# A change to a kernel

A Trainium2 kernel in raw Bass. Each change is traced through the code before it is run; then its result is given, and at the end why.

## The inputs

From the reference program:

~~~python
kernel_name = 'mk_recurrent_d2_jaxref_r8_9d55b3'
~~~

The reference program's inputs, by name, type and shape:

~~~text
L0_attn_x: float32 [1, 2048, 128]
L0_attn_W: float32 [256, 128]
L0_ffn_conv_w: float32 [128, 128, 3]
L0_ffn_conv_b: float32 [128]
L0_ffn_wqkv: float32 [384, 128]
L0_ffn_bqkv: float32 [384]
L0_ffn_wo: float32 [128, 128]
L0_ffn_bo: float32 [128]
L0_ffn_ln1_g: float32 [128]
L0_ffn_ln1_b: float32 [128]
L0_ffn_gate_w: float32 [128, 8]
L0_ffn_gate_b: float32 [8]
L0_ffn_w1: float32 [8, 128, 512]
L0_ffn_b1: float32 [8, 512]
L0_ffn_w2: float32 [8, 512, 128]
L0_ffn_b2: float32 [8, 128]
L0_ffn_ln2_g: float32 [128]
L0_ffn_ln2_b: float32 [128]
L1_attn_w_norm: float32 [128]
L1_attn_W_in: float32 [512, 128]
L1_attn_W_dt: float32 [256, 256]
L1_attn_b_dt: float32 [256]
L1_attn_W_out: float32 [128, 256]
L1_ffn_Wr: float32 [128, 16]
L1_ffn_br: float32 [16]
L1_ffn_W1: float32 [16, 128, 512]
L1_ffn_W3: float32 [16, 128, 512]
L1_ffn_W2: float32 [16, 512, 128]
L1_ffn_gamma: float32 [16, 128]
L1_ffn_beta: float32 [16, 128]
~~~

## The kernel

This version passes the check below. Parts that the changes do not touch are left out, as marked.

~~~python
from contextlib import ExitStack
import concourse.bass as bass
from concourse import mybir
ALU = mybir.AluOpType
ACT = mybir.ActivationFunctionType
AX = mybir.AxisListType
F32 = mybir.dt.float32
BF16 = mybir.dt.bfloat16
U32 = mybir.dt.uint32
P = 128
N = 2048
T = N // P
CH = 512
C = N // CH
TC = CH // P
EPS = 1e-5
H = 16
DH = P // H
PARTS = 3
# ... lines 20 to 24 left out
VROW = DH + 1
VW = 32
QUADS = P // VW
BLOCKS = C * H
STEPS = TC * BLOCKS
LEAD = 8
SLOTS = 3
EARLY = 3
# ... lines 33 to 41 stand in the diff
for _name, _w in (("ident", P), ("conv", 3 * P), ("qkv", 3 * P), ("gru", 2 * P),
                  ("wo", P), ("gate", E0), ("wr", E1), ("win", 2 * INNER), ("wdt", 2 * INNER),
# ... lines 44 to 48 left out
COLS = {}
_at = 0
for _name, _w in (("conv_b", 1), ("bq", 1), ("bk", 1), ("b1", E0 * FT), ("b_dt", 2), ("w_norm", 1),
                  ("ln1_g", 1), ("ln1_b", 1), ("token", T), ("spare", NT), ("bo", 1)):
    COLS[_name] = (_at, _at + _w)
    _at += _w
COLS_W = _at
# ... lines 56 to 62 stand in the diff
W_ALL = 3 * F1
PICK = 32
class Chain:
    def __init__(self, eng, sem):
        self.eng, self.sem, self.base, self.n = eng, sem, 0, 0
    def did(self, ins):
        ins.then_inc(self.sem, 1)
        self.n += 1
    def settle(self):
        self.eng.wait_ge(self.sem, self.base + self.n)
    def step(self, ins):
        self.did(ins)
        self.settle()
    def total(self):
        return self.base + self.n
    def at(self, count):
        self.base, self.n = count, 0
class Order:
    def __init__(self, *steps):
        self.at = {step: i + 1 for i, step in enumerate(steps)}
        self.total = len(steps)
    def n(self, step, c):
        return self.at[step, c]
class Steps:
    def __init__(self, **steps):
        self.banks, self.before, at = steps, {}, 0
        for name, n in steps.items():
            self.before[name] = at
            at += n
        self.total = at
    def n(self, step, c=None):
        return self.before[step] + (self.banks[step] if c is None else c + 1)
def bank_of(n):
    return (n - 1) % 8
def build(nc, x, mats, cols, rows, b2, gains, pick, tri, ones, w1, w2, w_all, out):
    with ExitStack() as ctx:
        def sb(name, shape, dt=F32):
            return ctx.enter_context(nc.sbuf_tensor(name, shape, dt))
# ... lines 101 to 108 stand in the diff
        big = sb("big", [P, E1 * W_ALL])
        q_all = big[:, 0:H * N // 2].bitcast(BF16).rearrange("p (h n) -> p h n", h=H)
        k_all = big[:, H * N // 2:H * N // 2 + H * KEYS // 2].bitcast(BF16).rearrange("p (h n) -> p h n", h=H)
# ... lines 112 to 116 left out
        late = sb("late", [P, N])
        gate_c = late
        ones_row = sb("ones_row", [1, P])
        v_cols = sb("v_cols", [P, T * H * VROW + VW])
        V = v_cols[:, 0:T * H * VROW].rearrange("p (t h w) -> p t h w", t=T, h=H)
        o_sum = sb("o_sum", [P, 2, CH])
# ... lines 123 to 125 left out
        col_sb = sb("col_sb", [P, COLS_W])
# ... lines 127 to 141 left out
        m_turned = sb("m_turned", [P, 2, VW], BF16)
        zeros = sb("zeros", [P, TC])
# ... lines 144 to 150 stand in the diff
        gate_p = sb("gate_p", [P, T, E0])
        gate_rest = sb("gate_rest", [P, T, E0])
# ... lines 153 to 158 left out
        xn2 = xn
# ... lines 160 to 163 left out
        lam = [tmpT, ctx_sb[:, :, :].rearrange("p t d -> p (t d)")]
        z_tmp = [w1_buf[:, 0, :], w1_buf[:, 1, :], w2_buf[:, 0, :], w2_buf[:, 1, :]]
# ... lines 166 to 171 left out
        rp, place = (route[:, i * T * E1:(i + 1) * T * E1].rearrange("p (t e) -> p t e", t=T) for i in range(2))
        tot, upto = (route[:, i * T * E1:(i + 1) * T * E1].rearrange("p (e t) -> p e t", t=T) for i in range(2, 4))
# ... lines 174 to 179 stand in the diff
        hot_w = late[:, N // 2:N // 2 + T * 2 * E1].rearrange("p (t e) -> p t e", t=T)
        hot_wT = ctx_sb[0:2 * E1, :, :].rearrange("p t d -> p (t d)")
# ... lines 182 to 184 left out
        end = sb("end", [P, E1])
        pos = sb("pos", [P, 2, T])
# ... lines 187 to 209 stand in the diff
        m_dram = nc.dram_tensor("m_dram", [BLOCKS, P, VW], BF16, kind="Internal").ap()
        o_dram = nc.dram_tensor("o_dram", [C, P, H, CH], F32, kind="Internal").ap()
# ... lines 212 to 214 left out
        def col(name, i=0):
            return col_sb[:, COLS[name][0] + i:COLS[name][0] + i + 1]
        def row(name):
            return row_sb[:, ROWS[name][0]:ROWS[name][1]]
        ident = mat("ident")
# ... lines 220 to 224 left out
        cols_in = sem("cols_in")
# ... lines 226 to 228 left out
        pool_chain = sem("pool_chain")
# ... lines 230 to 257 left out
        pv_done = sem("pv_done")
# ... lines 259 to 282 left out
        h_dve = sem("h_dve")
        p_mm = sem("p_mm")
# ... lines 285 to 291 stand in the diff
        rms_inv = sem("rms_inv")
        h_norm = sem("h_norm")
        h_norm_pool = sem("h_norm_pool")
        route_exp = sem("route_exp")
        mask_set = sem("mask_set")
# ... lines 297 to 308 stand in the diff
        g_mm = sem("g_mm")
        g_act = sem("g_act")
        g_dve = sem("g_dve")
        gt_mm = sem("gt_mm")
        gt_act = sem("gt_act")
        yt_mm = sem("yt_mm")
        yt_dve = sem("yt_dve")
# ... lines 316 to 323 stand in the diff
        hot_act = sem("hot_act")
        shift_mm = sem("shift_mm")
# ... lines 326 to 343 left out
        POST_MM = Steps(O=C, Y=C, G=1, p=C, s=2)
        P_BANKS, S_BANKS = (1, 2, 3, 7), (6, 0)
        POST_ACT = Steps(Y=C, p=C, s=2)
# ... lines 347 to 355 stand in the diff
            return b // H, b % H
        def key_tile(s, r):
# ... lines 358 to 371 left out
        def load_chunk(eng, qc, p):
            a = (0, 0, 0, 1, 1, 1, 2)[p]
            at = slice(qc * CH, (qc + 1) * CH)
            for g in range(2):
                rows_of = slice(g * GROUP + p * DH, g * GROUP + (p + 1) * DH)
                eng.dma_start(q_all[rows_of, :, at], parts_dram[0, a, :, at].rearrange("(h d) n -> d h n", h=H))\
                    .then_inc(chunk_in, 16)
# ... lines 379 to 385 stand in the diff
            for c in range(C):
                sp.dma_start(x_sb[:, c * TC:(c + 1) * TC, :], xv[:, c * TC:(c + 1) * TC, :]).then_inc(x_in[c], 16)
# ... lines 388 to 396 left out
            sp.wait_ge(proj_act, PROJ.n("K", C - 1))
# ... lines 398 to 463 left out
            for k in range(4):
                w = E1 * W_ALL // 4
                sp.dma_start(big[:, k * w:(k + 1) * w], w_all[:, k * w:(k + 1) * w]).then_inc(wall_in, 16)
            for e in range(2, E0, 2):
                for par in range(2):
                    sp.wait_ge(h_mm, C * FT * (e + par - 1))
# ... lines 470 to 491 stand in the diff
            for c in range(C):
                for k, y in enumerate((y1, y2)):
                    at = k * N + c * CH
                    sp.dma_start(y[:, c * TC:(c + 1) * TC, :],
                                 yt_dram[at:at + CH, :].rearrange("(t p) d -> p t d", p=P)).then_inc(rows_back[c], 16)
# ... lines 497 to 502 left out
        def _(pool):
            ch = Chain(pool, pool_chain)
            nc.gpsimd.memset(xnT[:, 0:1], 0.0).then_inc(edges_set, 1)
            pool.wait_ge(edges_set, 1)
            nc.gpsimd.memset(xnT[:, N + 1:N + 2], 0.0).then_inc(edges_set, 1)
# ... lines 508 to 512 left out
            ch.step(nc.gpsimd.memset(v_cols[:, T * H * VROW:T * H * VROW + VW], 0.0))
            nc.gpsimd.memset(ones_row[:, :], 1.0).then_inc(consts_set, 1)
# ... lines 515 to 532 stand in the diff
                ch.step(nc.gpsimd.tensor_tensor(sT[:, at], sT[:, at], sig_h[:, at], ALU.add))
                nc.gpsimd.tensor_tensor(sT[:, at], sT[:, at], gate_z[:, at], ALU.mult).then_inc(gru_mix, 1)
            def split_maxima(b):
# ... lines 536 to 547 left out
                nc.gpsimd.tensor_tensor(m_cols[:, 2 * TC:3 * TC], m_rest[:, :], zeros[:, :], ALU.add).then_inc(mp_ready, 1)
# ... lines 549 to 567 left out
            for b in range(BLOCKS):
# ... lines 569 to 580 left out
                if b > H and b % H == 12:
# ... lines 582 to 612 stand in the diff
            act.dma_start(mat_sb[:, P:MATS_1], mats[:, P:MATS_1]).then_inc(mats_in, 16)
            act.dma_start(col_sb[:, :], cols[:, :]).then_inc(cols_in, 16)
# ... lines 615 to 621 left out
            nc.scalar.copy(ident_bf[:, :], ident).then_inc(identb_set, 1)
            def copy_turned(c):
# ... lines 624 to 627 left out
                nc.scalar.copy(xnT[:, 1 + c * CH:1 + (c + 1) * CH], PS[:, bank_of(n), :]).then_inc(proj_act, 1)
# ... lines 629 to 774 left out
            for c in range(C):
                act.wait_ge(second_mm, SECOND_MM.n("B", c))
                nc.scalar.activation(hT[:, c * CH:(c + 1) * CH], PS[:, bank_of(SECOND_MM.n("B", c)), :], ACT.Copy,
                                     scale=col("w_norm")).then_inc(second_act, 1)
            for j in range(2):
                for c in range(C):
                    n = SECOND_MM.n("UW"[j], c)
                    act.wait_ge(second_mm, n)
                    nc.scalar.activation(u[j][:, c * CH:(c + 1) * CH], PS[:, bank_of(n), :], ACT.Silu)\
                        .then_inc(second_act, 1)
            for j in range(2):
                for c in range(C):
                    n = SECOND_MM.n("M", j * C + c)
                    act.wait_ge(second_mm, n)
                    if j:
                        act.wait_ge(te_set, 1)
                    nc.scalar.activation(lam[j][:, c * CH:(c + 1) * CH], PS[:, bank_of(n), :], ACT.Sigmoid,
                                         bias=col("b_dt", j)).then_inc(second_act, 1)
            act.wait_ge(pos_set, 1)
            act.wait_ge(hot_w_set, 2)
            for j in range(2):
                for c in range(C):
# ... lines 797 to 845 stand in the diff
            act.wait_ge(yt_mm, NT)
            act.wait_ge(g_mm, NT)
            for c in range(C):
                act.wait_ge(shift_mm, c + 1)
                nc.scalar.copy(chunk_shift(c), PS[:, C + c, :].rearrange("p (t d) -> p t d", t=TC)).then_inc(shift_act, 1)
# ... lines 851 to 855 left out
        def _(dve):
# ... lines 857 to 1031 left out
            v.tensor_tensor(rp[:, :, :], PS[:, bank_of(SECOND_MM.n("L")), 0:T * E1].rearrange("p (t e) -> p t e", e=E1),
                            row("br").unsqueeze(1).broadcast_to([P, T, E1]), ALU.add).then_inc(second_dve, 1)
# ... lines 1034 to 1052 left out
                ch.did(v.tensor_tensor(hot[:, k, :, :], row("iota")[:, 0:E1].unsqueeze(1).broadcast_to([P, T, E1]),
                                       over_e(top_f[:, k, :]), ALU.is_equal))
# ... lines 1055 to 1063 left out
            ch.step(v.tensor_scalar(te_thr[:, :], row("iota")[:, 0:T], float(P), None, ALU.mult))
# ... lines 1065 to 1075 left out
            v.tensor_tensor(place[:, :, :], upto[:, :, :].rearrange("p e t -> p t e"), kb[:, 0, :, :],
                            ALU.add).then_inc(second_dve, 1)
            dve.wait_ge(second_dve, SECOND_DVE.n("K"))
# ... lines 1079 to 1108 stand in the diff
                v.tensor_tensor(chunk(s1, c), PS[:, bank_of(n), :].rearrange("p (t d) -> p t d", t=TC),
# ... lines 1110 to 1177 stand in the diff
                dve.wait_ge(shift_act, c + 1)
                g1, g2 = (PS[:, 2 * c:2 * c + 2, :].rearrange("p b (i w) -> p (b i) w", i=2)[:, :, i * P:(i + 1) * P]
# ... lines 1180 to 1184 left out
                v.tensor_tensor(chunk(y1, c), chunk(y1, c), chunk_shift(c), ALU.add).then_inc(mixed, 1)
            for c in range(C):
                dve.wait_ge(silu1, c + 1)
                ch.step(v.tensor_tensor(chunk(y1, c), chunk(y1, c), chunk(s1, c), ALU.mult))
                v.tensor_tensor(chunk(x_sb, c), chunk(x_sb, c), chunk(y1, c), ALU.add).then_inc(done, 1)
        @block.tensor
        def _(pe):
            pe.wait_ge(ident_in, 16)
            def transposes(c):
                def mms(bank):
                    for i in range(TC):
                        pe.wait_ge(xn_ready, c * TC + i + 1)
                        last = pe.transpose(bank[:, i * P:(i + 1) * P], xn[:, c * TC + i, :], ident)
                    return last
                return mms
            def conv(c):
                def mms(bank):
                    pe.wait_ge(proj_act, PROJ.n("T", min(c + 1, C - 1)))
                    for k in range(3):
                        last = pe.matmul(bank, mat("conv")[:, k * P:(k + 1) * P], xnT[:, c * CH + k:c * CH + k + CH],
# ... lines 1205 to 1210 left out
            def values(c):
                def mms(bank):
                    pe.matmul(bank, ones_row[:, :], row("bv")[0:1, :], start=True, stop=False)
                    for i in range(TC):
                        t = c * TC + i
                        last = pe.matmul(bank[:, i * P:(i + 1) * P], xcT[:, t * P:(t + 1) * P],
# ... lines 1217 to 1219 left out
            def first(step, c, mms):
# ... lines 1221 to 1319 left out
            def fill(step, c, mms):
                mms(PS[:, bank_of(POST_MM.n(step, c)), :]).then_inc(post_mm, 1)
# ... lines 1322 to 1346 left out
                fill("Y", c, turn_tiles(lambda i: x1[:, c * TC + i, :]))
# ... lines 1348 to 1376 left out
            def fill(step, c, mms):
                mms(PS[:, bank_of(SUM_MM.n(step, c)), :]).then_inc(sum_mm, 1)
            def turn_sum(c):
                pe.wait_ge(r_dve, c + 1)
                fill("R", c, turn_tiles(lambda i: ctxT[:, (c * TC + i) * P:(c * TC + i + 1) * P]))
# ... lines 1382 to 1396 left out
            for c in range(C):
                def mms(bank):
                    for i in range(TC):
                        last = pe.transpose(bank[0:E0, i * P:(i + 1) * P], gate_p[:, c * TC + i, :], ident)
# ... lines 1401 to 1404 left out
            for c in range(2):
                def mms(bank):
                    for i in range(2 * TC):
                        last = pe.transpose(bank[0:PARTS * PICK, i * P // 2:(i + 1) * P // 2].bitcast(BF16),
# ... lines 1409 to 1424 left out
            def fill(step, c, mms):
                mms(PS[:, bank_of(SECOND_MM.n(step, c)), :]).then_inc(second_mm, 1)
            pe.wait_ge(sum_act, C)
            pe.wait_ge(sum_dve, C)
            def logits(c):
                pe.wait_ge(second_act, SECOND_ACT.n("A", c))
                for t in range(c * TC, (c + 1) * TC):
                    last = pe.matmul(PS[:, bank_of(SECOND_MM.n("L")), t * E1:(t + 1) * E1], xn2T[:, t * P:(t + 1) * P],
# ... lines 1433 to 1436 left out
                fill("A", c, turn_tiles(lambda i: xn2[:, c * TC + i, :]))
# ... lines 1438 to 1445 left out
                fill("B", c, turn_tiles(lambda i: hN[:, c * TC + i, :]))
            def from_h(part, c):
                return lambda bank: pe.matmul(bank, mat("win")[:, part * P:(part + 1) * P],
                                              hT[:, c * CH:(c + 1) * CH], start=True, stop=True)
# ... lines 1450 to 1460 left out
            for c in range(C):
                if c == C - 1:
                    pe.wait_ge(second_act, SECOND_ACT.n("U", 0))
                fill("W", c, from_h(1, c))
            for j in range(2):
                for c in range(C):
                    def mms(bank):
                        for i in range(2):
                            at = (i * 2 + j) * P
                            last = pe.matmul(bank, mat("wdt")[:, at:at + P], u[i][:, c * CH:(c + 1) * CH],
# ... lines 1471 to 1473 left out
                    if j == 0:
                        pe.wait_ge(second_act, SECOND_ACT.n("W", c))
# ... lines 1476 to 1485 stand in the diff
                        at = slice((c * TC + i) * P, (c * TC + i + 1) * P)
                        for j in range(2):
# ... lines 1488 to 1552 stand in the diff
            pe.wait_ge(g_dve, NT)
            for c in range(C):
                for i in range(TC):
                    mm = pe.transpose(PS[0:2 * E1, c, i * P:(i + 1) * P], hot_w[:, c * TC + i, :], ident)
                mm.then_inc(hot_mm, 1)
            pe.wait_ge(yt_dve, NT)
            pe.wait_ge(xt_act, NT)
            for c in range(C):
                pe.wait_ge(hot_act, c + 1)
                for i in range(TC):
                    at = slice((c * TC + i) * P, (c * TC + i + 1) * P)
                    mm = pe.matmul(PS[:, C + c, i * P:(i + 1) * P], hot_wT[:, at], gains_sb[:, 2 * P:3 * P],
                                   start=True, stop=True)
                mm.then_inc(shift_mm, 1)
# ... lines 1567 to 1572 left out
def kernel(**inputs):
# ... lines 1574 to 1588 left out
    cols = {"conv_b": g["L0_ffn_conv_b"][:, None], "bq": bqkv[0][:, None], "bk": bqkv[1][:, None],
# ... lines 1590 to 1592 left out
            "token": np.arange(N, dtype=np.float32).reshape(T, P).T,
# ... lines 1594 to 1600 stand in the diff
    w_all = np.concatenate([g["L1_ffn_W1"], g["L1_ffn_W3"], tiles(g["L1_ffn_W2"])], axis=2)
    pick = np.zeros((PARTS, PICK, E0, P), np.uint16)
# ... lines 1603 to 1627 left out
~~~

## The check

Each version is built for the chip and then run in the instruction-level simulator with its race detector on. The run must end, and the outputs must be finite and agree with the reference within bounds. A version can fail by a data race, a semaphore race, a deadlock, NaN or inf, wrong values, a read of memory that it has not written, or a refusal by the build. The simulator fills memory that was never written with NaN and refuses most reads of bytes that still belong to an earlier tile.

## Change 1, to the kernel above

~~~diff
--- before.py
+++ after.py
@@ -33,9 +33,10 @@
 E0, F0 = 8, 512
 E1, F1 = 16, 512
 FT = F0 // P
-LOOP = 8
-NT = LOOP * -(-((2 * N + (P - 1) * E1) // P) // LOOP)
-ROW_W = P + 2
+NT = 16 * -(-((2 * N + (P - 1) * E1) // P) // 16)
+GROUPS = [*(range(i, i + 4) for i in range(0, NT - 4, 4)), range(NT - 4, NT - 2), range(NT - 2, NT - 1),
+          range(NT - 1, NT)]
+XT, RING = 4, 16
 INNER = 2 * P
 MATS = {}
 _at = 0
@@ -56,7 +57,7 @@
 ROWS = {}
 _at = 0
 for _name, _w in (("bv", CH), ("ln2_g", P), ("ln2_b", P),
-                  ("gate_b", E0), ("br", E1), ("iota", NT)):
+                  ("gate_b", E0), ("br", E1), ("iota", P)):
     ROWS[_name] = (_at, _at + _w)
     _at += _w
 ROWS_W = _at
@@ -101,8 +102,7 @@
         def sem(name):
             return ctx.enter_context(nc.semaphore(name))
         x_sb = sb("x_sb", [P, T, P])
-        xn_rows = sb("xn_rows", [P, T, ROW_W])
-        xn = xn_rows[:, :, 0:P]
+        xn = sb("xn", [P, T, P])
         xnT = sb("xnT", [P, N + 2])
         sT = sb("sT", [P, N])
         xcT = sb("xcT", [P, N])
@@ -144,7 +144,7 @@
         den = sb("den", [P, QUADS, CH // 8])
         probs = [ctx_sb[:, :, :].rearrange("p t d -> p (t d)").rearrange("p (s q) -> p s q", s=TC),
                  xnT[:, 0:N].rearrange("p (s q) -> p s q", s=TC),
-                 xn_rows[:, :, :].rearrange("p t d -> p (t d)")[:, 0:N].rearrange("p (s q) -> p s q", s=TC)]
+                 xn[:, :, :].rearrange("p t d -> p (t d)").rearrange("p (s q) -> p s q", s=TC)]
         ctxT = tmpT
         x1 = xn
         x1T = xnT[:, 0:N]
@@ -174,6 +174,15 @@
         rs = sb("rs", [P, T])
         top = sb("top", [P, T, 8])
         top_i = sb("top_i", [P, T, 8], U32)
+        near_i, far_i = (gate_rest[:, :, :].rearrange("p t e -> p (t e)")[:, i * 2 * T:(i + 1) * 2 * T].bitcast(U32)
+                         .rearrange("p (k t) -> p k t", k=2) for i in range(2))
+        slots = den[:, :, :].rearrange("p a q -> p (a q)")
+        found, slot_f = slots[:, 0:2 * NT], slots[:, 2 * NT:3 * NT]
+        near, far = (slots[:, at:at + 2 * T].rearrange("p (k t) -> p k t", k=2) for at in (3 * NT, 3 * NT + 2 * T))
+        in_tile = v_cols[:, 0:T * P].bitcast(BF16).rearrange("p (k t r) -> p k t r", k=2, t=T)
+        of_tile = [a.bitcast(BF16).rearrange("p (t n) -> p t n", t=T) for a in (
+            late[:, 0:T * NT], o_sum[:, :, :].rearrange("p a q -> p (a q)")[:, 0:T * NT])]
+        dest, token = (gate_p[:, :, :].rearrange("p t e -> p (t e)")[:, i * NT:(i + 1) * NT].bitcast(U32) for i in range(2))
         top_f = sb("top_f", [P, 2, T])
         wgt = sb("wgt", [P, 2, T])
         hot = w2_buf[:, 0, :].rearrange("p (k t e) -> p k t e", k=2, t=T)
@@ -187,23 +196,18 @@
         pos_i = sb("pos_i", [P, 2, T], U32)
         te_thr = sb("te_thr", [P, T])
         te = sb("te", [P, NT])
-        other = sb("other", [P, 4])
-        dest_f = sb("dest_f", [P, NT])
-        dest = sb("dest", [P, LOOP], U32)
         te_i = sb("te_i", [1, NT], U32)
         te_cmp = hN[:, 0:NT * E1 // P, :].rearrange("p a b -> p (a b)").rearrange("p (t e) -> p t e", e=E1)
-        xt = late[:, 0:4 * ROW_W].rearrange("p (s w) -> p s w", s=4)
+        xt = late[:, 0:XT * P].rearrange("p (s w) -> p s w", s=XT)
         xtT = w1_buf[:, 1, :].rearrange("p (s d) -> p s d", s=4)
         hid = v_cols[:, 0:2 * CH].rearrange("p (s f) -> p s f", s=2)
         hidT = w2_buf
-        y_ring = xnT[:, 0:LOOP * P].rearrange("p (s d) -> p s d", s=LOOP)
-        y_mom = sb("y_mom", [P, LOOP, 2])
-        y_st = sb("y_st", [P, LOOP, 6])
-        y_rstd = sb("y_rstd", [P, LOOP])
-        FILL = NT // 4
+        y_ring = xnT[:, 0:RING * P].rearrange("p (s d) -> p s d", s=RING)
+        y_mom = sb("y_mom", [P, RING, 2])
+        y_st = sb("y_st", [P, RING, 6])
+        y_rstd = sb("y_rstd", [P, RING])
         spare = col_sb[:, COLS["spare"][0]:COLS["spare"][1]]
-        empty = v_cols[:, 0:FILL * ROW_W].rearrange("p (n w) -> p n w", w=ROW_W)
-        xg_dram = nc.dram_tensor("xg_dram", [NT * P, ROW_W], F32, kind="Internal").ap()
+        xn_dram = nc.dram_tensor("xn_dram", [N, P], F32, kind="Internal").ap()
         yt_dram = nc.dram_tensor("yt_dram", [3 * N + NT * P, P], F32, kind="Internal").ap()
         PS = ctx.enter_context(nc.psum_tensor("PS", [P, 8, CH], F32))
         parts_dram = nc.dram_tensor("parts_dram", [2, PARTS, P, N], BF16, kind="Internal").ap()
@@ -285,7 +289,11 @@
         y_mm = sem("y_mm")
         r_dve = sem("r_dve")
         wall_in = sem("wall_in")
-        zero_out = sem("zero_out")
+        xn_out = sem("xn_out")
+        near_set = sem("near_set")
+        in_tile_set = sem("in_tile_set")
+        of_tile_set = sem("of_tile_set")
+        token_set = sem("token_set")
         norm3 = sem("norm3")
         rms_sum = sem("rms_sum")
         rms_root = sem("rms_root")
@@ -297,12 +305,13 @@
         pos_set = sem("pos_set")
         hot_w_set = sem("hot_w_set")
         te_set = sem("te_set")
-        scattered = sem("scattered")
         second_mm = sem("second_mm")
         second_act = sem("second_act")
         second_dve = sem("second_dve")
-        z_used = sem("z_used")
+        z0_used = sem("z0_used")
+        z1_used = sem("z1_used")
         s_gated = sem("s_gated")
+        lam_scan = sem("lam_scan")
         xt_in = [sem(f"xt_in{i}") for i in range(4)]
         xt_mm = sem("xt_mm")
         xt_act = sem("xt_act")
@@ -316,8 +325,6 @@
         y_var = sem("y_var")
         y_std = sem("y_std")
         y_norm = sem("y_norm")
-        other_set = sem("other_set")
-        dest_set = sem("dest_set")
         y_out = sem("y_out")
         rows_back = [sem(f"rows_back{c}") for c in range(C)]
         hot_mm = sem("hot_mm")
@@ -347,9 +354,9 @@
         POST_DVE = Steps(O=C, G=1)
         HB, PB = 4, 6
         SUM_MM = Steps(R=C, S=C)
-        SECOND_MM = Steps(A=C, L=1, B=C, U=C, K=1, W=C, M=2 * C, Z=2 * C, Y=C)
+        SECOND_MM = Steps(A=C, L=1, B=C, U=C, K=1, W=C, M=2 * C, R=1, Z=2 * C, Y=C)
         SECOND_ACT = Steps(A=C, B=C, U=C, W=C, M=2 * C, Z=2 * C)
-        SECOND_DVE = Steps(L=1, K=1, Y=C)
+        SECOND_DVE = Steps(L=1, K=1, R=1, Y=C)
         H1B, H3B, GB, XB, YB = 0, 2, 4, 5, 6
         SB, MB, PVB = 0, SLOTS, SLOTS + 4
         def block_of(b):
@@ -379,7 +386,8 @@
         def chunk_shift(c):
             return big[:, c * CH:(c + 1) * CH].rearrange("p (t d) -> p t d", t=TC)
         def z_memory_free(eng):
-            eng.wait_ge(z_used, 2 * C)
+            eng.wait_ge(z0_used, C)
+            eng.wait_ge(z1_used, C)
         @block.sync
         def _(sp):
             xv = x.rearrange("(t p) d -> p t d", p=P)
@@ -470,22 +478,10 @@
                     sp.dma_start(w1_buf[:, par, :], w1[e + par]).then_inc(w1_in[par], 16)
                     sp.wait_ge(y_mm, C * FT * (e + par - 1))
                     sp.dma_start(w2_buf[:, par, :], w2[e + par]).then_inc(w2_in[par], 16)
-            sp.wait_ge(scattered, 16 * 2 * T)
-            def load_tile(n, k):
-                sp.dma_start(xt[:, k, :], xg_dram[bass.ds(n * P, P), :]).then_inc(xt_in[k], 16)
-            for k in range(4):
-                load_tile(k, k)
-            for k in range(4):
-                sp.wait_ge(xt_mm, k + 1)
-                sp.wait_ge(dest_set, k + 1)
-                load_tile(4 + k, k)
-            with sp.Fori(1, NT // LOOP) as b:
-                for half in range(2):
-                    for k in range(4):
-                        n = LOOP * b + 4 * half + k
-                        sp.wait_ge(xt_mm, n - 3)
-                        sp.wait_ge(dest_set, n - 3)
-                        load_tile(n, k)
+            for c in range(C):
+                sp.wait_ge(norm3, (c + 1) * TC)
+                sp.dma_start(xn_dram.rearrange("(t p) d -> p t d", p=P)[:, c * TC:(c + 1) * TC, :],
+                             xn2[:, c * TC:(c + 1) * TC, :]).then_inc(xn_out, 16)
             z_memory_free(sp)
             sp.wait_ge(s_gated, C)
             sp.wait_ge(y_out, 16 * NT)
@@ -515,18 +511,6 @@
             pool.wait_ge(consts_set, 2)
             ch.step(nc.gpsimd.memset(reset[:, :, :], 1.0))
             ch.step(nc.gpsimd.memset(reset[:, :, 0:1], 0.0))
-            def clear_slots():
-                pool.wait_ge(pv_done, STEPS)
-                ch.step(nc.gpsimd.memset(empty[:, :, :], 0.0))
-                pool.wait_ge(cols_in, 16)
-                ch.step(nc.gpsimd.memset(empty[:, :, P + 1:P + 2], -1.0))
-                for k in range(NT // FILL):
-                    if k > 0:
-                        pool.wait_ge(zero_out, 16 * k)
-                    ch.step(nc.gpsimd.tensor_copy(empty[:, :, P:P + 1],
-                                                  spare[:, k * FILL:(k + 1) * FILL].unsqueeze(2)))
-                    pool.dma_start(xg_dram.rearrange("(n p) d -> p n d", p=P)[:, k * FILL:(k + 1) * FILL, :],
-                                   empty[:, :, :]).then_inc(zero_out, 16)
             def mix_gates(c):
                 at = slice(c * CH, (c + 1) * CH)
                 pool.wait_ge(gates_set, 2 * (c + 1))
@@ -582,31 +566,39 @@
                     scale_sum(b // H - 1)
             sum_quads(C - 1)
             scale_sum(C - 1)
-            clear_slots()
-            pool_total = ch.total()
             pool.wait_ge(rms_inv, 1)
             pool.wait_ge(norm3, T)
             for t in range(T // 2, T):
                 nc.gpsimd.tensor_scalar(hN[:, t, :], xn2[:, t, :], rms[:, t:t + 1], None, ALU.mult)\
                     .then_inc(h_norm_pool, 1)
-            pool.wait_ge(zero_out, 16 * (NT // FILL))
-            pool.wait_ge(pos_set, 1)
-            for t in range(T):
-                for k in range(2):
-                    pool.indirect_dma_start(xg_dram[:, :], bass.IndirectOffsetOnAxis(ap=pos_i[:, k, t:t + 1], axis=0),
-                                            xn_rows[:, t, :], None).then_inc(scattered, 16)
-            def scatter_outputs(b, half):
-                pool.wait_ge(y_norm, b + 1)
-                ch.did(pool.nop())
-                for k in range(4 * half, 4 * half + 4):
-                    pool.indirect_dma_start(yt_dram[:, :], bass.IndirectOffsetOnAxis(ap=dest[:, k:k + 1], axis=0),
-                                            y_ring[:, k, :], None).then_inc(y_out, 16)
-            scatter_outputs(0, 0)
-            scatter_outputs(1, 1)
-            with pool.Fori(1, NT // LOOP) as b:
-                for half in range(2):
-                    scatter_outputs(2 * b + half, half)
-            pool.wait_ge(pool_chain, pool_total + NT // 4)
+            pool.wait_ge(near_set, 1)
+            nc.gpsimd.tensor_tensor(in_tile[:, 1, :, :], row("iota").unsqueeze(1).broadcast_to([P, T, P]),
+                                    near[:, 1, :].unsqueeze(2).broadcast_to([P, T, P]), ALU.is_equal)\
+                .then_inc(in_tile_set, 1)
+            pool.wait_ge(lam_scan, 1)
+            for c in range(C):
+                pool.wait_ge(second_act, SECOND_ACT.n("Z", c))
+                nc.gpsimd.tensor_tensor(lam[0][:, c * CH:(c + 1) * CH], lam[0][:, c * CH:(c + 1) * CH], z_tmp[c],
+                                        ALU.mult).then_inc(z0_used, 1)
+            def gather_slots(n):
+                if n >= XT:
+                    pool.wait_ge(xt_mm, n - XT + 1)
+                pool.indirect_dma_start(xt[:, n % XT, :], None, xn_dram[:, :],
+                                        bass.IndirectOffsetOnAxis(ap=token[:, n:n + 1], axis=0))\
+                    .then_inc(xt_in[n % XT], 16)
+            def scatter_outputs(i):
+                pool.wait_ge(y_norm, i + 1)
+                for n in GROUPS[i]:
+                    pool.indirect_dma_start(yt_dram[:, :], bass.IndirectOffsetOnAxis(ap=dest[:, n:n + 1], axis=0),
+                                            y_ring[:, n % RING, :], None).then_inc(y_out, 16)
+            pool.wait_ge(xn_out, 16 * C)
+            pool.wait_ge(token_set, 1)
+            for n in range(NT):
+                gather_slots(n)
+                if n >= 15 and n % 4 == 3:
+                    scatter_outputs((n - 15) // 4)
+            for i in range((NT - 12) // 4, len(GROUPS)):
+                scatter_outputs(i)
         @block.scalar
         def _(act):
             act.dma_start(ident, mats[:, 0:P]).then_inc(ident_in, 16)
@@ -797,49 +789,40 @@
                     n = SECOND_MM.n("Z", j * C + c)
                     act.wait_ge(second_mm, n)
                     if j:
-                        act.wait_ge(z_used, c + 1)
+                        act.wait_ge(z0_used, c + 1)
                     nc.scalar.activation(z_tmp[c], PS[:, bank_of(n), :], ACT.Silu).then_inc(second_act, 1)
-            def copy_slots(n, k):
+            def copy_slots(n):
                 act.wait_ge(xt_mm, n + 1)
-                if not (isinstance(n, int) and n < 4):
+                if n >= XT:
                     act.wait_ge(g_mm, n - 3)
-                nc.scalar.copy(xtT[:, k % 4, :], PS[:, XB, 0:P]).then_inc(xt_act, 1)
-            def gate_slots(n, k):
+                nc.scalar.copy(xtT[:, n % 4, :], PS[:, XB, 0:P]).then_inc(xt_act, 1)
+            def gate_slots(n):
                 act.wait_ge(g_mm, n + 1)
-                if not (isinstance(n, int) and n < 2):
+                if n >= 2:
                     act.wait_ge(gt_mm, n - 1)
-                nc.scalar.activation(hid[:, k % 2, :], PS[:, H1B + k % 2, :], ACT.Silu).then_inc(g_act, 1)
-            def copy_hidden(n, k):
+                nc.scalar.activation(hid[:, n % 2, :], PS[:, H1B + n % 2, :], ACT.Silu).then_inc(g_act, 1)
+            def copy_hidden(n):
                 act.wait_ge(gt_mm, n + 1)
-                if not (isinstance(n, int) and n < 2):
+                if n >= 2:
                     act.wait_ge(yt_mm, n - 1)
-                nc.scalar.copy(hidT[:, k % 2, :], PS[:, GB, :]).then_inc(gt_act, 1)
-            def roots(b, half):
-                act.wait_ge(y_var, b + 1)
-                at = slice(4 * half, 4 * half + 4)
+                nc.scalar.copy(hidT[:, n % 2, :], PS[:, GB, :]).then_inc(gt_act, 1)
+            def roots(i):
+                act.wait_ge(y_var, i + 1)
+                at = slice(GROUPS[i][0] % RING, GROUPS[i][-1] % RING + 1)
                 nc.scalar.activation(y_rstd[:, at], y_rstd[:, at], ACT.Sqrt).then_inc(y_std, 1)
-            def experts_act(b, first, last):
-                for k in range(LOOP):
-                    n = LOOP * b + k
-                    if not (last and k == LOOP - 1):
-                        gate_slots(n + 1, k + 1)
-                    copy_hidden(n, k)
-                    if not (last and k >= LOOP - 3):
-                        copy_slots(n + 3, k + 3)
-                    if k == 1 and not first:
-                        roots(2 * b - 1, 1)
-                    if k == 5:
-                        roots(2 * b, 0)
             z_memory_free(act)
-            copy_slots(0, 0)
-            copy_slots(1, 1)
-            copy_slots(2, 2)
-            gate_slots(0, 0)
-            experts_act(0, True, False)
-            with act.Fori(1, NT // LOOP - 1) as b:
-                experts_act(b, False, False)
-            experts_act(NT // LOOP - 1, False, True)
-            roots(NT // 4 - 1, 1)
+            for n in range(3):
+                copy_slots(n)
+            gate_slots(0)
+            for n in range(NT):
+                if n + 1 < NT:
+                    gate_slots(n + 1)
+                copy_hidden(n)
+                if n + 3 < NT:
+                    copy_slots(n + 3)
+                for i, group in enumerate(GROUPS):
+                    if n == min(max(group[-1] + 2, NT - 2 if group[-1] >= NT - 6 else 0), NT - 1):
+                        roots(i)
             for c in range(C):
                 act.wait_ge(hot_mm, c + 1)
                 nc.scalar.copy(hot_wT[:, c * CH:(c + 1) * CH], PS[0:2 * E1, c, :]).then_inc(hot_act, 1)
@@ -1079,30 +1062,65 @@
             for k in range(2):
                 ch.step(v.tensor_tensor(rp[:, :, :], hot[:, k, :, :], place[:, :, :], ALU.mult))
                 ch.step(v.tensor_reduce(pos[:, k, :], rp[:, :, :], AX.X, ALU.add))
-            dve.wait_ge(cols_in, 16)
-            ch.did(v.tensor_copy(xn_rows[:, :, P:P + 1], col_sb[:, COLS["token"][0]:COLS["token"][1]].unsqueeze(2)))
-            ch.did(v.tensor_copy(xn_rows[:, :, P + 1:P + 2], top_f[:, 0, :].unsqueeze(2)))
+            v.tensor_copy(pos_i[:, :, :], pos[:, :, :]).then_inc(pos_set, 1)
+            dve.wait_ge(pos_set, 1)
+            ch.did(v.tensor_scalar(near_i[:, :, :], pos_i[:, :, :], P - 1, None, ALU.bitwise_and))
+            ch.did(v.tensor_scalar(far_i[:, :, :], pos_i[:, :, :], 7, None, ALU.logical_shift_right))
             ch.settle()
-            v.tensor_copy(pos_i[:, :, :], pos[:, :, :]).then_inc(pos_set, 1)
+            v.tensor_copy(near[:, :, :], near_i[:, :, :]).then_inc(near_set, 1)
+            ch.did(v.tensor_copy(far[:, :, :], far_i[:, :, :]))
+            ch.settle()
+            for k in range(2):
+                ch.did(v.tensor_tensor(of_tile[k][:, :, NT:2 * NT], row("iota")[:, 0:NT].unsqueeze(1).broadcast_to([P, T, NT]),
+                                       far[:, k, :].unsqueeze(2).broadcast_to([P, T, NT]), ALU.is_equal))
+            ch.settle()
+            for k in range(2):
+                ch.did(v.tensor_tensor(of_tile[k][:, :, 0:NT], of_tile[k][:, :, NT:2 * NT],
+                                       row("iota")[:, k * T + 1:(k + 1) * T + 1].unsqueeze(2).broadcast_to([P, T, NT]),
+                                       ALU.mult))
+            ch.settle()
+            for k in range(2):
+                v.tensor_scalar(of_tile[k][:, :, NT:2 * NT], of_tile[k][:, :, NT:2 * NT], col("token"), None, ALU.mult)\
+                    .then_inc(of_tile_set, 1)
+            dve.wait_ge(near_set, 1)
+            v.tensor_tensor(in_tile[:, 0, :, :], row("iota").unsqueeze(1).broadcast_to([P, T, P]),
+                            near[:, 0, :].unsqueeze(2).broadcast_to([P, T, P]), ALU.is_equal).then_inc(of_tile_set, 1)
             for k in range(2):
                 v.tensor_tensor(hot_w[:, :, k * E1:(k + 1) * E1], hot[:, k, :, :], over_e(wgt[:, k, :]), ALU.mult)\
                     .then_inc(hot_w_set, 1)
             dve.wait_ge(second_act, SECOND_ACT.n("B"))
             dve.wait_ge(second_mm, SECOND_MM.n("B"))
-            ch.step(v.tensor_tensor(te_cmp, row("iota").unsqueeze(2).broadcast_to([P, NT, E1]),
+            ch.step(v.tensor_tensor(te_cmp, row("iota")[:, 0:NT].unsqueeze(2).broadcast_to([P, NT, E1]),
                                     end[:, :].unsqueeze(1).broadcast_to([P, NT, E1]), ALU.is_ge))
             ch.step(v.tensor_reduce(te[:, :], te_cmp, AX.X, ALU.add))
             ch.step(v.tensor_scalar(te[:, :], te[:, :], float(E1 - 1), None, ALU.min))
             v.tensor_copy(te_i[:, :], te[0:1, :]).then_inc(te_set, 1)
-            dve.wait_ge(second_act, SECOND_ACT.n("M"))
-            for j in range(2):
+            def recur(j):
+                dve.wait_ge(second_mm, SECOND_MM.n("M"))
+                dve.wait_ge(second_act, SECOND_ACT.n("M", j * C + C - 1))
                 ch.step(v.scalar_tensor_tensor(u[j][:, :], lam[j][:, :], 1.0, u[j][:, :], ALU.subtract, ALU.mult))
-                ch.step(v.tensor_tensor_scan(lam[j][:, :], lam[j][:, :], u[j][:, :], 0.0, ALU.mult, ALU.subtract))
-            for j in range(2):
-                for c in range(C):
-                    dve.wait_ge(second_act, SECOND_ACT.n("Z", j * C + c))
-                    v.tensor_tensor(lam[j][:, c * CH:(c + 1) * CH], lam[j][:, c * CH:(c + 1) * CH], z_tmp[c],
-                                    ALU.mult).then_inc(z_used, 1)
+                v.tensor_tensor_scan(lam[j][:, :], lam[j][:, :], u[j][:, :], 0.0, ALU.mult, ALU.subtract)\
+                    .then_inc(lam_scan, 1)
+            def place_tokens():
+                n = SECOND_MM.n("R")
+                dve.wait_ge(second_mm, n)
+                v.tensor_copy(found[:, :], PS[:, bank_of(n), 0:2 * NT]).then_inc(second_dve, 1)
+                dve.wait_ge(second_dve, SECOND_DVE.n("R"))
+                ch.step(v.scalar_tensor_tensor(slot_f[:, :], found[:, 0:NT], float(P), found[:, NT:2 * NT],
+                                               ALU.mult, ALU.add))
+                ch.step(v.scalar_tensor_tensor(slot_f[:, :], slot_f[:, :], float(P), spare, ALU.subtract, ALU.subtract))
+                ch.step(v.scalar_tensor_tensor(slot_f[:, :], found[:, 0:NT], 1.0, slot_f[:, :], ALU.min, ALU.mult))
+                ch.step(v.tensor_tensor(slot_f[:, :], slot_f[:, :], spare, ALU.add))
+                ch.step(v.tensor_copy(dest[:, :], slot_f[:, :]))
+                v.tensor_scalar(token[:, :], dest[:, :], N - 1, None, ALU.bitwise_and).then_inc(token_set, 1)
+            recur(0)
+            place_tokens()
+            recur(1)
+            dve.wait_ge(lam_scan, 2)
+            for c in range(C):
+                dve.wait_ge(second_act, SECOND_ACT.n("Z", C + c))
+                v.tensor_tensor(lam[1][:, c * CH:(c + 1) * CH], lam[1][:, c * CH:(c + 1) * CH], z_tmp[c],
+                                ALU.mult).then_inc(z1_used, 1)
             for c in range(C):
                 n = SECOND_MM.n("Y", c)
                 dve.wait_ge(second_mm, n)
@@ -1110,68 +1128,47 @@
                                 chunk(xn2, c), ALU.add).then_inc(second_dve, 1)
             dve.wait_ge(second_dve, SECOND_DVE.n("Y"))
             dve.nop().then_inc(s_gated, C)
-            def multiply(n, k):
+            def multiply(n):
                 dve.wait_ge(g_act, n + 1)
-                v.tensor_tensor(hid[:, k % 2, :], hid[:, k % 2, :], PS[:, H3B + k % 2, :], ALU.mult).then_inc(g_dve, 1)
-            def find_rows(n, k, loads):
-                dve.wait_ge(xt_in[k % 4], 16 * loads)
-                v.tensor_scalar(other[:, k % 4:k % 4 + 1], xt[:, k % 4, P + 1:P + 2], te[:, bass.ds(n, 1)], float(N),
-                                ALU.not_equal, ALU.mult).then_inc(other_set, 1)
-                dve.wait_ge(other_set, n + 1)
-                v.tensor_tensor(dest_f[:, bass.ds(n, 1)], xt[:, k % 4, P:P + 1], other[:, k % 4:k % 4 + 1], ALU.add)\
-                    .then_inc(dest_set, 1)
-            def take_output(n, k):
+                v.tensor_tensor(hid[:, n % 2, :], hid[:, n % 2, :], PS[:, H3B + n % 2, :], ALU.mult).then_inc(g_dve, 1)
+            def take_output(n):
+                r = n % RING
                 dve.wait_ge(yt_mm, n + 1)
-                if k % 4 == 0 and not (isinstance(n, int) and n < LOOP):
-                    dve.wait_ge(y_out, 16 * n - 64)
-                v.tensor_copy(y_ring[:, k, :], PS[:, YB + k % 2, 0:P]).then_inc(yt_dve, 1)
+                if n >= RING:
+                    dve.wait_ge(y_out, 16 * (n - RING + 1))
+                v.tensor_copy(y_ring[:, r, :], PS[:, YB + n % 2, 0:P]).then_inc(yt_dve, 1)
                 dve.wait_ge(yt_dve, n + 1)
-                ch.step(v.bn_stats(y_st[:, k, :], y_ring[:, k, :]))
-                ch.did(dve.nop())
-                ch.step(v.bn_aggr(y_mom[:, k, :], y_st[:, k, :]))
-                if k % 4 == 3:
-                    v.tensor_scalar(y_rstd[:, k - 3:k + 1], y_mom[:, k - 3:k + 1, 1], EPS, None, ALU.add)\
-                        .then_inc(y_var, 1)
-            def finish_outputs(b, half):
-                dve.wait_ge(dest_set, 4 * b + 4)
-                dve.wait_ge(y_std, b + 1)
-                at = slice(4 * half, 4 * half + 4)
-                ch.did(v.reciprocal(y_rstd[:, at], y_rstd[:, at]))
-                ch.did(v.tensor_copy(dest[:, at], dest_f[:, bass.ds(4 * b, 4)]))
+                ch.step(v.bn_stats(y_st[:, r, :], y_ring[:, r, :]))
+                ch.step(v.bn_aggr(y_mom[:, r, :], y_st[:, r, :]))
+                for group in GROUPS:
+                    if n == group[-1]:
+                        at = slice(group[0] % RING, r + 1)
+                        v.tensor_scalar(y_rstd[:, at], y_mom[:, at, 1], EPS, None, ALU.add).then_inc(y_var, 1)
+            def finish_outputs(i):
+                dve.wait_ge(y_std, i + 1)
+                at = slice(GROUPS[i][0] % RING, GROUPS[i][-1] % RING + 1)
+                ch.step(v.reciprocal(y_rstd[:, at], y_rstd[:, at]))
+                for n in GROUPS[i]:
+                    r = n % RING
+                    last = v.tensor_scalar(y_ring[:, r, :], y_ring[:, r, :], y_mom[:, r, 0:1], y_rstd[:, r:r + 1],
+                                           ALU.subtract, ALU.mult)
+                    if n < GROUPS[i][-1]:
+                        ch.did(last)
                 ch.settle()
-                for k in range(4 * half, 4 * half + 4):
-                    ch.did(v.tensor_scalar(y_ring[:, k, :], y_ring[:, k, :], y_mom[:, k, 0:1], y_rstd[:, k:k + 1],
-                                           ALU.subtract, ALU.mult))
-                ch.settle()
-                dve.nop().then_inc(y_norm, 1)
-            def experts_dve(b, first, last):
-                for k in range(LOOP):
-                    n = LOOP * b + k
-                    if not (last and k == LOOP - 1):
-                        multiply(n + 1, k + 1)
-                    if not (first and k == 0):
-                        take_output(n - 1, (k - 1) % LOOP)
-                    if not (last and k >= LOOP - 3):
-                        find_rows(n + 3, k + 3, 2 * b + 1 + (k + 3) // 4)
-                    if k == 2 and not first:
-                        finish_outputs(2 * b - 1, 1)
-                    if k == 6:
-                        finish_outputs(2 * b, 0)
+                last.then_inc(y_norm, 1)
             dve.wait_ge(te_set, 1)
-            for k in range(3):
-                find_rows(k, k, 1)
-            multiply(0, 0)
-            experts_dve(0, True, False)
-            per = LOOP * 3 + 2 * (2 + 4)
-            start = ch.total()
-            with dve.Fori(1, NT // LOOP - 1) as b:
-                ch.at(start + (b - 1) * per)
-                experts_dve(b, False, False)
-                assert ch.n == per, ch.n
-            ch.at(start + (NT // LOOP - 2) * per)
-            experts_dve(NT // LOOP - 1, False, True)
-            take_output(NT - 1, LOOP - 1)
-            finish_outputs(NT // 4 - 1, 1)
+            multiply(0)
+            for n in range(NT):
+                if n + 1 < NT:
+                    multiply(n + 1)
+                if n > 0:
+                    take_output(n - 1)
+                for i, group in enumerate(GROUPS):
+                    if n == group[-1] + 3 and group[-1] < NT - 4:
+                        finish_outputs(i)
+            take_output(NT - 1)
+            for i in range(len(GROUPS) - 4, len(GROUPS)):
+                finish_outputs(i)
             for c in range(C):
                 dve.wait_ge(rows_back[c], 16 * 2)
                 dve.wait_ge(gain_mm, (c + 1) * TC)
@@ -1476,10 +1473,24 @@
                     if i == C - 1:
                         pe.wait_ge(second_dve, SECOND_DVE.n("K"))
                     fill("M", i, mms)
+            def find_slots(bank):
+                for k in range(2):
+                    if k:
+                        pe.wait_ge(in_tile_set, 1)
+                    for t in range(T):
+                        last = pe.matmul(bank[:, 0:2 * NT], in_tile[:, k, t, :], of_tile[k][:, t, :],
+                                         start=(k == 0 and t == 0), stop=(k == 1 and t == T - 1))
+                return last
+            pe.wait_ge(second_act, SECOND_ACT.n("M", 0))
+            pe.wait_ge(of_tile_set, 3)
+            fill("R", 0, find_slots)
             for j in range(2):
                 for c in range(C):
-                    pe.wait_ge(second_act, SECOND_ACT.n("M", j * C + c))
-                    fill("Z", j * C + c, from_h(2 + j, c))
+                    i = j * C + c
+                    pe.wait_ge(second_act, SECOND_ACT.n("M", min(i + 1, 2 * C - 1)))
+                    if i == 2 * C - 1:
+                        pe.wait_ge(second_dve, SECOND_DVE.n("R"))
+                    fill("Z", i, from_h(2 + j, c))
             for c in range(C):
                 def mms(bank):
                     for i in range(TC):
@@ -1488,65 +1499,59 @@
                             last = pe.matmul(bank[:, i * P:(i + 1) * P], lam[j][:, at],
                                              mat("wout")[:, j * P:(j + 1) * P], start=(j == 0), stop=(j == 1))
                     return last
-                pe.wait_ge(z_used, C + c + 1)
+                pe.wait_ge(z0_used, c + 1)
+                pe.wait_ge(z1_used, c + 1)
                 pe.wait_ge(second_act, SECOND_ACT.n("Z", c))
                 fill("Y", c, mms)
             def expert(n):
                 return pe.value_load(te_i[0:1, bass.ds(n, 1)], min_val=0, max_val=E1 - 1)
-            def turn_slots(n, k, loads):
-                pe.wait_ge(xt_in[k % 4], 16 * loads)
-                if not (isinstance(n, int) and n == 0):
+            def turn_slots(n):
+                pe.wait_ge(xt_in[n % XT], 16 * (n // XT + 1))
+                if n > 0:
                     pe.wait_ge(xt_act, n)
-                pe.transpose(PS[:, XB, 0:P], xt[:, k % 4, 0:P], ident).then_inc(xt_mm, 1)
-            def hidden_slots(n, k):
+                pe.transpose(PS[:, XB, 0:P], xt[:, n % XT, :], ident).then_inc(xt_mm, 1)
+            def hidden_slots(n):
                 e = expert(n)
                 pe.wait_ge(xt_act, n + 1)
-                if not (isinstance(n, int) and n < 2):
+                if n >= 2:
                     pe.wait_ge(g_dve, n - 1)
                 for b, w in ((H1B, 0), (H3B, F1)):
-                    mm = pe.matmul(PS[:, b + k % 2, :], xtT[:, k % 4, :], big[:, bass.ds(e * W_ALL + w, F1)],
+                    mm = pe.matmul(PS[:, b + n % 2, :], xtT[:, n % 4, :], big[:, bass.ds(e * W_ALL + w, F1)],
                                    start=True, stop=True)
                 mm.then_inc(g_mm, 1)
-            def turn_hidden(n, k):
+            def turn_hidden(n):
                 pe.wait_ge(g_dve, n + 1)
-                if not (isinstance(n, int) and n == 0):
+                if n > 0:
                     pe.wait_ge(gt_act, n)
                 for f in range(F1 // P):
-                    mm = pe.transpose(PS[:, GB, f * P:(f + 1) * P], hid[:, k % 2, f * P:(f + 1) * P], ident)
+                    mm = pe.transpose(PS[:, GB, f * P:(f + 1) * P], hid[:, n % 2, f * P:(f + 1) * P], ident)
                 mm.then_inc(gt_mm, 1)
-            def outputs(n, k):
+            def outputs(n):
                 e = expert(n)
                 pe.wait_ge(gt_act, n + 1)
-                if not (isinstance(n, int) and n < 2):
+                if n >= 2:
                     pe.wait_ge(yt_dve, n - 1)
                 for f in range(F1 // P):
-                    mm = pe.matmul(PS[:, YB + k % 2, 0:P], hidT[:, k % 2, f * P:(f + 1) * P],
+                    mm = pe.matmul(PS[:, YB + n % 2, 0:P], hidT[:, n % 2, f * P:(f + 1) * P],
                                    big[:, bass.ds(e * W_ALL + 2 * F1 + f * P, P)],
                                    start=(f == 0), stop=(f == F1 // P - 1))
                 mm.then_inc(yt_mm, 1)
-            def experts_pe(b, first, last):
-                for k in range(LOOP):
-                    n = LOOP * b + k
-                    if not (last and k == LOOP - 1):
-                        hidden_slots(n + 1, k + 1)
-                    if not (first and k == 0):
-                        outputs(n - 1, k + 1)
-                    turn_hidden(n, k)
-                    if not (last and k >= LOOP - 3):
-                        turn_slots(n + 3, k + 3, 2 * b + 1 + (k + 3) // 4)
             pe.wait_ge(second_act, SECOND_ACT.total)
             pe.wait_ge(second_dve, SECOND_DVE.total)
             pe.wait_ge(te_set, 1)
             pe.wait_ge(wall_in, 64)
-            turn_slots(0, 0, 1)
-            turn_slots(1, 1, 1)
-            turn_slots(2, 2, 1)
-            hidden_slots(0, 0)
-            experts_pe(0, True, False)
-            with pe.Fori(1, NT // LOOP - 1) as b:
-                experts_pe(b, False, False)
-            experts_pe(NT // LOOP - 1, False, True)
-            outputs(NT - 1, 1)
+            for n in range(3):
+                turn_slots(n)
+            hidden_slots(0)
+            for n in range(NT):
+                if n + 1 < NT:
+                    hidden_slots(n + 1)
+                if n > 0:
+                    outputs(n - 1)
+                turn_hidden(n)
+                if n + 3 < NT:
+                    turn_slots(n + 3)
+            outputs(NT - 1)
             pe.wait_ge(hot_w_set, 2)
             pe.wait_ge(gt_act, NT)
             pe.wait_ge(g_act, NT)
@@ -1594,7 +1599,7 @@
             "spare": (2 * N + np.arange(NT * P, dtype=np.float32)).reshape(NT, P).T}
     rows = {"bv": np.tile(bqkv[2], TC),
             "ln2_g": g["L0_ffn_ln2_g"], "ln2_b": g["L0_ffn_ln2_b"], "gate_b": g["L0_ffn_gate_b"],
-            "br": g["L1_ffn_br"], "iota": np.arange(NT, dtype=np.float32)}
+            "br": g["L1_ffn_br"], "iota": np.arange(P, dtype=np.float32)}
     gamma, beta = g["L1_ffn_gamma"], g["L1_ffn_beta"]
     gains = np.zeros((2, E1, 3, P), np.float32)
     gains[0, :, 0], gains[1, :, 1], gains[0, :, 2], gains[1, :, 2] = gamma, gamma, beta, beta
~~~

### Trace

1. Hunks in order.
   - Constants: `NT`, new `GROUPS`, `XT, RING = 4, 16`; `LOOP` and `ROW_W` go.
   - `iota` row grows to P. `xn` is a plain tensor and `probs[2]` follows.
   - New views: `near_i`/`far_i` in `gate_rest`; `found`, `slot_f`, `near`, `far` in `den`; `in_tile` in `v_cols`; `of_tile` in `late` and `o_sum`; `dest`/`token` in `gate_p`.
   - `y_ring` takes 16 slots of `xnT`; `xn_dram` replaces `xg_dram`.
   - Semaphores: `xn_out`, `near_set`, `in_tile_set`, `of_tile_set`, `token_set`, `lam_scan`, `z0_used`, `z1_used`.
   - `SECOND_MM` and `SECOND_DVE` gain `R=1`.
   - SP writes `xn_dram`. Pool builds half of `in_tile`, multiplies `lam[0]`, gathers and scatters.
   - ACT, DVE and PE expert loops are unrolled; DVE gains `place_tokens` and `recur`; PE gains `find_slots`.

2. Constants. 2N + 127·16 = 6128, and 6128 // 128 = 47, so NT = 16·3 = 48, as before. `range(0, 44, 4)` gives eleven groups, indices 0 to 10, and index 10 is tiles 40..43. Then come index 11 (44, 45), index 12 (46) and index 13 (47). `len(GROUPS)` is 14.

3. View sizes. `slots`: 3·48 + 2·32 = 208 of 256 floats. `in_tile`: 2048 floats, 4096 bf16 = 2·16·128, inside 2336. `of_tile`: 768 floats, 1536 bf16 = 16·96; the `late` copy ends at 768 and `hot_w` begins at 1024. `dest`, `token`: 96 of 128. `y_ring`: 2048 of 2050. Tensor growth is about 240 bytes net per partition, too small to sum.

4. Banks for SECOND_MM: M is n = 19..26 (banks 2..7, 0, 1), R is 27 (bank 2), Z is 28..35 (banks 3..7, 0, 1, 2), Y is 36..39 (banks 3..6). R reuses M0's bank after `second_act, SECOND_ACT.n("M", 0)`. Z i reuses M(i+1)'s bank after the matching wait, and Z7 reuses R's bank after `pe.wait_ge(second_dve, SECOND_DVE.n("R"))`. Y follows `second_act` Z c. One start at k = 0, t = 0 opens the 32-matmul group, which fits the has_written rule in the Trainium skill's "PSUM — Partial Sum Buffer". The banks close.

5. Values of R. Columns 0:48 give k·16 + t + 1 (at most 32), columns 48:96 give p (at most 127); both are exact in bf16. `slot_f` = 128(kT+t+1) + p, minus 128, minus spare, times min(found, 1), plus spare: kN + token for a full slot, spare for an empty one. `dest & 2047` is a valid row of `xn_dram` either way. The old destination rule gives the same rows.

6. Do the `of_tile` writes precede PE's reads? Each in-place pass is behind `ch.settle()`, and the final three writes bring `of_tile_set` to 3, which PE awaits. Pool's half is behind `in_tile_set`. The removed `dve.wait_ge(cols_in, 16)` leaves DVE reading `col("token")` after results that descend from ACT's use of `col_sb`; ACT's own wait is left out. No failure is shown.

7. `recur(0)` waits for all M matmuls before overwriting `u`. Pool multiplies `lam[0]` after `lam_scan` 1, ACT reuses `z_tmp[c]` after `z0_used` c+1, and PE waits for both `z0_used` and `z1_used`. Pool's `in_tile` step precedes its `lam_scan` wait, so R does not wait in a cycle.

8. Gathers. Tile n uses slot n % 4 after `xt_mm` n−3, with one semaphore per slot. Scatter i is issued after gather 15+4i for i = 0..8; group i needs gathers only to 4i+7. Scatters 9..13 follow the loop. No cycle appears.

9. Does `dve.wait_ge(y_out, 16 * (n - RING + 1))` name one scatter? At n = 16 the wait is 16, while scatters 0..11 may be issued, since finishes 0, 1 and 2 run at DVE trips 6, 10 and 14. "DMA: Bandwidth & Descriptors" in the Trainium skill says DMAs in flight sharing a semaphore can fill each other's count. The old wait of 16n − 64 always equalled everything issued by then. This is a possible semaphore race; whether the checker treats one Pool queue as ordered is not shown.

10. Roots on ACT. Group 9 (last 39): trip 41. Group 10 (last 43): max(45, 46) = 46. Groups 11, 12 and 13: trip 47. `y_var` 14 comes from `take_output(47)`, whose inputs do not need these roots. Each group is rooted once.

11. Finishes on DVE. The loop test is `n == group[-1] + 3 and group[-1] < NT - 4`. Group 0 finishes at trip 6, group 5 (last 23) at 26, group 9 at 42. Group 10: 43 + 3 = 46 and 43 < 44 holds, so it finishes at trip 46, bringing `y_norm` to 11. The tail is `for i in range(len(GROUPS) - 4, len(GROUPS))`, that is 10, 11, 12, 13. Is group 10 finished twice? Yes: `y_std` is already at least 11, so nothing blocks it.

12. Consequences. Pool's `scatter_outputs(10)` is released by `y_norm` 11 and reads ring slots 8..11. The second `finish_outputs(10)` rewrites `y_rstd[:, 8:12]` by reciprocal and `y_ring` slots 8..11 in place. Its only outside wait is `y_std`; no DVE wait on `y_out` that lies between covers scatter 10, since the last, in `take_output(47)`, asks for 16·32 = 512, covering tiles 0..31. The DMA read and the DVE write are unordered.

13. The second finish also brings `y_norm` to 12. `scatter_outputs(11)` waits for 12, so it may read tiles 44 and 45 before their normalisation. Likewise scatter 12 waits for 13, reached after group 11, and scatter 13 for 14, reached after group 12. Each reads a slot whose normalising write is not ordered before it. Wrong values would follow on such schedules.

14. `last.then_inc(y_norm, 1)` sits on an instruction issued before `ch.settle()`, so earlier group writes are covered by DVE's strict FIFO rather than by the settle. This is weaker than steps 11 to 13.

15. Ranking. The double finish of group 10 exists on every schedule, leaving unordered accesses to `y_ring` against scatters 10 to 13. The shared `y_out` count is met earlier but depends on how completions on one queue are judged. The forecast is a data race on `y_ring`, with a semaphore race on `y_out` next and wrong values after it.

Verdict before the run: it fails with a data race (chance of passing: 5 in 100).

### Result

The version was refused by the build.

~~~text
AssertionError: tensor_tensor on nc.gpsimd: is_equal with in0 dt.float32, in1 dt.float32 and out dt.bfloat16 has no Pool-engine datapath: with a floating-point out the Pool engine runs only pow, or add, subtract and mult on floating-point inputs (neuron-cc: NCC_IBIR766 "the Pool engine only supports pow/add/subtract/mult for float TensorTensor", or NCC_IXCG966 / NCC_IXCG083 when in0 is a 32- or 64-bit integer); use nc.vector.tensor_tensor
  line 1630, in kernel: build(nc, **args)
  line 498, in build: @block.gpsimd
  line 575, in _: nc.gpsimd.tensor_tensor(in_tile[:, 1, :, :], row("iota").unsqueeze(1).broadcast_to([P, T, P]),
~~~

## Trying a fix

The build stops at line 575, the Pool call that writes `in_tile[:, 1, :, :]`. Its inputs, the `iota` row and `near`, are float32. Its output is bfloat16 because `in_tile` is a bitcast of `v_cols`, and its operation is `ALU.is_equal`. The message allows the Pool engine only pow, add, subtract and mult with a floating-point output. The change added this call; step 7 saw only its order. A repair can produce the same bfloat16 one-hot values on an engine whose `tensor_tensor` has the compare and still raise `in_tile_set` for `find_slots`. DVE already builds the k = 0 half that way after `near_set`, so the k = 1 half belongs beside it. The other printed Pool `tensor_tensor` calls use add or mult. Step 11's separate fault is mended too: group 10 already finishes at trip 46, so the tail must start at index 11.

~~~diff
--- before.py
+++ after.py
@@ -572,8 +572,4 @@
                 nc.gpsimd.tensor_scalar(hN[:, t, :], xn2[:, t, :], rms[:, t:t + 1], None, ALU.mult)\
                     .then_inc(h_norm_pool, 1)
-            pool.wait_ge(near_set, 1)
-            nc.gpsimd.tensor_tensor(in_tile[:, 1, :, :], row("iota").unsqueeze(1).broadcast_to([P, T, P]),
-                                    near[:, 1, :].unsqueeze(2).broadcast_to([P, T, P]), ALU.is_equal)\
-                .then_inc(in_tile_set, 1)
             pool.wait_ge(lam_scan, 1)
             for c in range(C):
@@ -1086,4 +1082,6 @@
             v.tensor_tensor(in_tile[:, 0, :, :], row("iota").unsqueeze(1).broadcast_to([P, T, P]),
                             near[:, 0, :].unsqueeze(2).broadcast_to([P, T, P]), ALU.is_equal).then_inc(of_tile_set, 1)
+            v.tensor_tensor(in_tile[:, 1, :, :], row("iota").unsqueeze(1).broadcast_to([P, T, P]),
+                            near[:, 1, :].unsqueeze(2).broadcast_to([P, T, P]), ALU.is_equal).then_inc(in_tile_set, 1)
             for k in range(2):
                 v.tensor_tensor(hot_w[:, :, k * E1:(k + 1) * E1], hot[:, k, :, :], over_e(wgt[:, k, :]), ALU.mult)\
@@ -1168,5 +1166,5 @@
                         finish_outputs(i)
             take_output(NT - 1)
-            for i in range(len(GROUPS) - 4, len(GROUPS)):
+            for i in range(len(GROUPS) - 3, len(GROUPS)):
                 finish_outputs(i)
             for c in range(C):
~~~

Both compares now run on DVE with the same dtypes, behind the `near_set` wait, and `in_tile_set` still reaches 1 before PE reads the second half. No wait is added, and the moved compare stands right behind the k = 0 compare, which PE already awaits, so no cycle is. The shorter tail leaves `y_norm` at 14, one count per group. The remaining risk is what the refusal hid: the shared `y_out` count of step 9, where up to twelve scatters may be issued while the wait counts one, or a reuse of memory behind left-out lines. Chance of passing: 52 in 100.

The patched version passed the check.

The run confirms that the compare builds on DVE and that the whole passes the check; the patched version was not run on a chip. The move cures the refusal; DVE now builds both halves of `in_tile`. The shorter tail was not tested alone, so the run does not prove that the double finish would fail.

## Why change 1 failed

The deciding rule comes from the message: a Pool `tensor_tensor` with a floating-point output has no comparison. A bitcast sets the dtype that counts, so the output here is bfloat16 although `v_cols` is declared F32; either is a floating-point output. Before the change no such instruction existed: `xg_dram` was filled by plain DMAs from `empty` and then by scatters, and the printed Pool arithmetic was fills, copies, additions and multiplications.

On a chip. The build refuses this version, so no program exists and nothing reaches a chip.

The trace in hindsight. Step 6 tested only ordering with "Pool's half is behind `in_tile_set`" and assumed that the instruction is legal. The printed `ALU.is_equal`, the `bitcast(BF16)` of `in_tile` and the F32 default of `sb` showed the combination; the rule itself is printed only in the message. Step 5 checked the exactness of the bf16 values, not the legality of the instruction that writes them. Its last sentence, that the old destination rule gives the same rows, is true of full slots only. An empty slot carried -1 as its expert, so the old rule added N to its spare number, where the new code leaves the spare number alone. Neither row lies in the first 2N rows that SP reads back, so no result changes.

Step 8 says that group i needs gathers only to 4i+7. On ACT, `roots(i)` at trip 4i+5 stands behind `copy_slots(4i+8)`, which needs gather 4i+8 (for i = 0..8). Scatter i is issued after gather 15+4i, so the step's conclusion that no cycle appears stands.

Steps 11 to 13 hold on recount. No run reached that fault alone: the build refused the version that had it, and the patched version starts the tail at `len(GROUPS) - 3`.

Step 9's shared `y_out` wait stays in the patched version, and the check raised nothing there. That does not prove it safe. An uncounted increment is safe when it is ordered after the wait or after the increments that the wait counted. Step 15 ranked run-time faults first, although a refusal by the build precedes all of them.

To carry over. When a change puts a `tensor_tensor` on Pool, check the ALU operation against the input and output dtypes, bitcasts included, before tracing its semaphores: with a floating-point output only pow, or add, subtract and mult on floating-point inputs, are accepted there.
